# A change to a kernel

A Trainium2 kernel in raw Bass. Each change is traced through the code before it is run; then its result is given, and at the end why.

## The inputs

The reference program's inputs, by name, type and shape:

~~~text
x: float32 [100000, 128]
src: int32 [25000]
dst: int32 [25000]
edge_attr_50: float32 [25000, 50]
edge_weight: float32 [25000]
L0_gnn_W_n2m: float32 [128, 64]
L0_gnn_W_edge: float32 [50, 64]
L0_gnn_W_q: float32 [64, 64]
L0_gnn_b_q: float32 [64]
L0_gnn_W_k: float32 [64, 64]
L0_gnn_b_k: float32 [64]
L0_gnn_W_v: float32 [64, 64]
L0_gnn_b_v: float32 [64]
L0_gnn_W_e: float32 [64, 64]
L0_gnn_W_skip: float32 [64, 64]
L0_gnn_b_skip: float32 [64]
L0_gnn_W_beta: float32 [192, 1]
L0_gnn_W_m2n: float32 [64, 128]
L1_gnn_w1: float32 [128, 128]
L1_gnn_w2: float32 [128, 128]
L1_gnn_b: float32 [128]
~~~

## The kernel

This version passes the check below. Parts that the changes do not touch are left out, as marked.

~~~python
from contextlib import ExitStack
import concourse.bass as bass
from concourse import mybir
F32 = mybir.dt.float32
BF16 = mybir.dt.bfloat16
I32 = mybir.dt.int32
ALU = mybir.AluOpType
ACT = mybir.ActivationFunctionType
AX_X = mybir.AxisListType.X
P = 128
D = 128
DM = 64
R = 50
H = 4
C = DM // H
NJ = 4
GN = NJ * P
U = 4
EPS = 1e-5
TOP = 88.0
FAR = 1e38
NZ = 3
NP = 1
QSCALE = 1.0 / C ** 0.5
def wait(eng, sem, value):
    if not (isinstance(value, int) and value <= 0):
        eng.wait_ge(sem, value)
def live(k, lag, n):
    return not isinstance(k, int) or 0 <= k - lag < n
def back(k, u, it, lag):
    return k - lag, (u - lag) % U, it + (u - lag) // U
def uses(n, slot):
    return -(-(n - slot) // U)
def run_steps(eng, n, lag, step):
    first, whole = max(1, -(-lag // U)), (n - 1) // U
    for k in range(first * U):
        step(k, k % U, k // U)
    with eng.Fori(first, whole) as it:
        for u in range(U):
            step(it * U + u, u, it)
    for k in range(whole * U, n + lag):
        step(k, k % U, k // U)
def gnn_kernel(nc, x, xT, src, dst, ea, eaT, ew, w_n2mT, w_edgeT, w_q, b_q, w_k, b_k, w_v, b_v,
               w_e, w_skip, b_skip, w_beta, w_m2n, w_1, w_2, b_1, out):
    N = x.shape[0]
    E = src.shape[1]
    T = -(-E // (P * U)) * U
    EP = P * T
    G = -(-N // (GN * U)) * U
    assert G == T and G * GN - N < GN and EP - E < T
    VLAST = T - (EP - E)
    T2 = T // 2
    T4 = T // NJ
    G1 = T2 // 2
    GC = G1 + 8
    UV = 12
    h_tab = nc.dram_tensor("h_tab", (N, D), F32, kind="Internal").ap()
    h_two = nc.dram_tensor("h_two", (GC * GN, D), F32, kind="Internal").ap()
    hd_scr = nc.dram_tensor("hd_scr", (T2, P, 2 * D), F32, kind="Internal").ap()
    dst_tab = nc.dram_tensor("dst_s", (EP + 2, 1), I32, kind="Internal").ap()
    ea_s = nc.dram_tensor("ea_s", (EP, R), F32, kind="Internal").ap()
    ea_t = ea_s.rearrange("(p t) r -> p t r", p=P)
    eaT_s = nc.dram_tensor("eaT_s", (T2, R, 2 * P), F32, kind="Internal").ap()
    src_tab = nc.dram_tensor("src_s", (E, 1), I32, kind="Internal").ap()
    ew_tab = nc.dram_tensor("ew_s", (E, 1), F32, kind="Internal").ap()
    dst_s, src_s, ew_s = (tab.rearrange("n a -> a n") for tab in (dst_tab, src_tab, ew_tab))
    with ExitStack() as ctx:
        def sb(name, shape, dt=F32):
            return ctx.enter_context(nc.sbuf_tensor(name, shape, dt))
        def sem(name):
            return ctx.enter_context(nc.semaphore(name))
        pt = ctx.enter_context(nc.psum_tensor("pt", [P, 2, 512], F32))
        pk = ctx.enter_context(nc.psum_tensor("pk", [P, 2, 512], F32))
        pd = ctx.enter_context(nc.psum_tensor("pd", [P, 2, NJ, 256], F32))
# ... lines 75 to 78 left out
        agg = xdT_all
# ... lines 80 to 82 left out
        def scan_part(first, n):
            return scan_buf[:, H * first:H * (first + n)].rearrange("p (h t) -> p h t", h=H)
# ... lines 85 to 93 left out
        ew_t = sb("ew_t", [P, T])
        gidx = sb("gidx", [P, T, 2], I32)
        sidx = sb("sidx", [P, T], I32)
        ring_a = sb("ring_a", [P, U, D])
        ring_b = sb("ring_b", [P, U, D])
        pair = sb("pair", [P, 2, 2 * D])
        carg = pair[:, 0, 0:D]
        ea_in = sb("ea_in", [P, 1, R])
        q_sb = sb("q_sb", [P, 2, DM])
        prod = sb("prod", [P, 2, DM])
        o3 = sb("o3", [P, 2, 2 * DM])
        xg = sb("xg", [P, U, GN])
        hd_own = sb("hd_own", [P, 2 * D])
        hd2 = [ring_a[:, 0:2, :].rearrange("p a f -> p (a f)"), ring_a[:, 2:4, :].rearrange("p a f -> p (a f)"),
               ring_b[:, 2:4, :].rearrange("p a f -> p (a f)"), hd_own[:, :]]
        stats_b = sb("stats_b", [P, U, 2, 3])
        lv_b = sb("lv_b", [P, U, 2])
        rs_b = sb("rs_b", [P, U, 2])
        nb_b = sb("nb_b", [P, U, 2])
        xgT = scan_buf[:, 0:U * GN].rearrange("p (u n) -> p u n", u=U)
        hpre = sb("hpre", [P, U, GN])
        hpre_b = scan_buf[:, 2 * GN:4 * GN].rearrange("p (u n) -> p u n", u=U)
        hout_own = sb("hout", [P, 2, GN])
        hout = [hout_own[:, 0, :], hout_own[:, 1, :],
                scan_buf[:, U * GN:(U + 1) * GN], scan_buf[:, (U + 1) * GN:(U + 2) * GN]]
        idx2 = sb("idx2", [P, U, 2], I32)
# ... lines 120 to 126 left out
        def rs_of(ju, i):
            return rs[:, ju, i // 2, i % 2:i % 2 + 1]
        def nb_of(ju, i):
            return nb[:, ju, i // 2, i % 2:i % 2 + 1]
        def mean_of(ju, i):
            return stats[:, ju, i // 2, i % 2, 1:2]
        ident = sb("ident", [P, P])
# ... lines 134 to 137 left out
        r_o = sb("r_o", [P, 2, 2 * D + 1])
        r_c = sb("r_c", [DM, D + 1])
        ones3 = sb("ones3", [P, P], BF16)
# ... lines 141 to 144 left out
        bias_z4 = bias3[:, 2 * D + 1:3 * D + 1].rearrange("p (a n) -> p a n", a=1).to_broadcast([P, NJ, D])
# ... lines 146 to 166 left out
        CH = EP // 8
# ... lines 168 to 183 left out
        S = {n: sem(n) for n in (
            "w_in", "fill_e", "pad_in", "ea_cp", "z_cp", "edge_in", "edge_in2", "padded", "id0", "id1", "fills", "gp_fill", "wprod", "wcopy",
            "rows", "r_o", "rows_in", "dsteps", "issued", "drops", "drop_in", "checked", "ordered",
            "g_all", "g_iota", "g_rank", "ranked", "g_one", "g_ea", "g_out", "g_back", "g_turn",
            "t_a", "xsT_a", "kv_a", "q_a", "v_a", "pr_a", "al_a",
            "mm_d1", "cl_d1", "em_d1", "ep_d1", "be_d1", "pre_d1", "bn_d1", "lv_d1", "rs_d1", "nb_d1", "na_d1",
            "sc", "sc_pe", "sc_act",
            "os_b1", "t_b1", "oT_b1", "mm_b1", "cl_b1", "em_b1", "xb_b1", "ep_b1", "be_b1", "pre_b1", "bn_b1",
            "lv_b1", "rs_b1", "h_b1", "na_b1",
            "h_cp", "agg_b2", "run_b2", "t_d2", "hT_d2", "mm_d2", "u_d2", "bn_d2", "lv_d2", "rs_d2", "out_d2", "na_d2",
            "ag_c", "t_c", "tc_c", "mm_c", "u_c", "bn_c", "lv_c", "rs_c", "z_c")}
        ring = {n: [sem(f"{n}{u}") for u in range(U)] for n in (
            "xs_in", "xd_in", "ea_in", "xg_in", "xgT_in", "h_st",
            "hd_st", "h_sc", "hs_in", "hg_in", "z_st", "hd_in", "z_sc")}
        last = T // U * 16
        n0 = N - GN
        def node0(g):
            return n0 if isinstance(g, int) and g == G - 1 else g * GN
        def rows_of(tab, g):
            b = node0(g)
            if isinstance(b, int):
                return tab[b:b + GN, :].rearrange("(p j) f -> p (j f)", j=NJ)
            return tab[bass.ds(b, GN), :].rearrange("(p j) f -> p (j f)", j=NJ)
        def store_group(eng, tab, st, j, ju):
            if isinstance(j, int) and j == G - 1:
                for q in range(U):
                    eng.wait_ge(ring[st][q], last - (16 if q == ju else 0))
            eng.dma_start(rows_of(tab, j), hout[ju]).then_inc(ring[st][ju], 16)
        val_row = val[:, :, :, :].rearrange("p h c t -> p (h c t)")
        hv_in = [sem(f"hv_in{i}") for i in range(UV)]
        def h_rows(g):
            if g < G1:
                return xg[:, g % U, :]
            i = (g - G1) % UV
            return val_row[:, i * GN:(i + 1) * GN]
        def h_sem(g):
            return ring["hg_in"][g % U] if g < G1 else hv_in[(g - G1) % UV]
        def h_uses(g):
            return 16 * (g // U + 1) if g < G1 else 16 * ((g - G1) // UV + 1)
        def bank_of(g):
            return (g - G1 + 1) % 2 if g >= G1 else 0
        block = ctx.enter_context(nc.Block())
        @block.sync
        def _(sp):
# ... lines 228 to 239 left out
            sp.dma_start(ew_t[0:P - 1, :], ew[0:1, 0:(P - 1) * T].rearrange("a (p t) -> (a p) t", t=T))\
                .then_inc(S["edge_in"], 16)
            sp.dma_start(ew_t[P - 1:P, 0:VLAST], ew[0:1, (P - 1) * T:E]).then_inc(S["edge_in"], 16)
            sp.wait_ge(S["drops"], 1)
            sp.dma_start(drop_row, drop_p).then_inc(S["drop_in"], 16)
            sp.wait_ge(S["rows"], 1)
            for i in range(3):
                sp.dma_start(bias3[i:i + 1, :], brow_b[0:1, i, :]).then_inc(S["rows_in"], 16)
            sp.wait_ge(S["r_o"], 1)
            sp.dma_start(r_o[DM:P, 1, :], r_o[0:DM, 0, :]).then_inc(S["rows_in"], 16)
            sp.wait_ge(S["ea_cp"], 16)
            sp.wait_ge(S["ordered"], 1)
            def step_a(k, u, it):
                if live(k, 0, T):
                    if u % 2 == 0:
                        wait(sp, S["kv_a"], k - 2)
                        sp.dma_start(pair[0:R, u // 2, :], eaT_s[k // 2, :, :] if isinstance(k, int)
                                     else eaT_s[bass.ds(it * 2 + u // 2, 1), :, :].rearrange("a r n -> (a r) n"))\
                            .then_inc(ring["ea_in"][u // 2], 16)
                    wait(sp, S["pre_d1"], k - U + 1)
                    sp.dma_start(xg[:, u, :], rows_of(x, k)).then_inc(ring["xg_in"][u], 16)
                    wait(sp, S["mm_d1"], k - U + 1)
                    sp.dma_start(xgT[:, u, :], xT[k, :, :] if isinstance(k, int)
                                 else xT[bass.ds(k, 1), :, :].rearrange("a p n -> (a p) n"))\
                        .then_inc(ring["xgT_in"][u], 16)
                if live(k, 2 * U, T):
                    j, ju, _ = back(k, u, it, 2 * U)
                    wait(sp, S["na_d1"], j + 1)
                    store_group(sp, h_tab, "h_st", j, ju)
            run_steps(sp, T, 2 * U, step_a)
            for q in range(U):
                sp.wait_ge(ring["h_st"][q], last)
            def load_h(g):
                if U <= g < G1:
                    sp.wait_ge(S["u_d2"], g - U + 1)
                elif g >= G1 + UV:
                    sp.wait_ge(S["u_d2"], g - UV + 1)
                if g == G1:
                    sp.wait_ge(S["os_b1"], T2)
                if g == GC:
                    for q in range(U):
                        sp.wait_ge(ring["h_sc"][q], 32 * uses(T2, q))
                sp.dma_start(h_rows(g), rows_of(h_two if g < GC else h_tab, g)).then_inc(h_sem(g), 16)
            for g in range(GC):
                sp.dma_start(rows_of(h_two, g), rows_of(h_tab, g)).then_inc(S["h_cp"], 16)
            sp.wait_ge(S["h_cp"], 16 * GC)
            sp.wait_ge(S["mm_d1"], G)
# ... lines 287 to 289 left out
            for s in range(T2 + 5):
                j, g = s - 5, s // 2 + 2
                if j >= 0:
                    sp.wait_ge(S["h_b1"], j + 1)
                    sp.wait_ge(S["na_b1"], j + 1)
                    sp.dma_start(hd_scr[j, :, :], hd2[j % U]).then_inc(ring["hd_st"][j % U], 16)
                if s % 2 == 1 and U <= g < G1:
                    load_h(g)
            for g in range(G1, G):
                load_h(g)
            for q in range(U):
                sp.wait_ge(ring["hd_st"][q], 16 * uses(T2, q))
            for q in range(T4):
                u = q % U
                if q >= U:
                    sp.wait_ge(S["u_c"], q - U + 1)
                sp.dma_start(xg[:, u, :].rearrange("p (a n) -> p a n", a=2),
                             hd_scr[2 * q:2 * q + 2, :, :].rearrange("a p n -> p a n"))\
                    .then_inc(ring["hd_in"][u], 16)
            for q in range(U):
                sp.wait_ge(ring["z_st"][q], last)
                sp.wait_ge(ring["z_sc"][q], NJ * 16 * uses(T4, q))
        @block.gpsimd
        def _(gp):
            gp.memset(ident[:, :], 0.0).then_inc(S["id0"], 1)
            gp.wait_ge(S["id0"], 1)
            gp.affine_select(out=ident[:, :], in_=ident[:, :], compare_op=ALU.not_equal, fill=1.0, base=0,
# ... lines 317 to 319 left out
            with gp.If(unsorted > 0):
                gp.wait_ge(S["z_cp"], 16)
                gp.wait_ge(S["ea_cp"], 16)
                gp.dma_start(dst_all.bitcast(I32), dst_s[0:1, 1:EP + 1].to_broadcast([P, EP])).then_inc(S["g_all"], 16)
                gp.iota(jrow.bitcast(I32), [[1, CH]], base=0, channel_multiplier=0).then_inc(S["g_iota"], 1)
                gp.iota(eidx.bitcast(I32), [[1, T]], base=0, channel_multiplier=T).then_inc(S["g_iota"], 1)
                gp.memset(ea_in[:, 0, :], 0.0).then_inc(S["g_one"], 1)
                gp.wait_ge(S["g_one"], 1)
                gp.wait_ge(S["ranked"], 1)
# ... lines 329 to 358 left out
                gp.dma_start(ew_t[0:P - 1, :], ew_s[0:1, 0:(P - 1) * T].rearrange("a (p t) -> (a p) t", t=T))\
                    .then_inc(S["g_back"], 16)
                gp.dma_start(ew_t[P - 1:P, 0:VLAST], ew_s[0:1, (P - 1) * T:E]).then_inc(S["g_back"], 16)
                for i, shift in enumerate((1, 0, 2)):
                    gp.dma_start(d_int[i], dst_s[0:1, shift:shift + EP].rearrange("a (p t) -> (a p) t", t=T))\
                        .then_inc(S["g_back"], 16)
                with gp.Fori(0, T2) as q:
                    for i in range(2):
# ... lines 367 to 369 left out
                        gp.dma_start(eaT_s[bass.ds(q, 1), :, i * P:(i + 1) * P].rearrange("a r p -> p (a r)"),
                                     ea_in[:, 0, :], allow_slow_non_contiguous=True).then_inc(S["g_turn"], 16)
                        gp.wait_ge(S["g_turn"], q * 64 + (32 * i + 32))
                gp.wait_ge(S["g_back"], 7 * 16)
# ... lines 374 to 376 left out
            for k in range(T):
# ... lines 378 to 380 left out
                gp.indirect_dma_start(out=ring_a[:, u, :], out_offset=None, in_=x[:, :],
                                      in_offset=bass.IndirectOffsetOnAxis(ap=gidx[:, k, 0:1], axis=0))\
                    .then_inc(ring["xs_in"][u], 16)
                gp.indirect_dma_start(out=ring_b[:, u, :], out_offset=None, in_=x[:, :],
                                      in_offset=bass.IndirectOffsetOnAxis(ap=gidx[:, k, 1:2], axis=0))\
                    .then_inc(ring["xd_in"][u], 16)
            for q in range(U):
                gp.wait_ge(ring["h_st"][q], last)
            gp.wait_ge(S["h_cp"], 16 * GC)
            for k in range(T2):
                u = k % U
                gp.wait_ge(S["h_b1"], k + 1)
                gp.wait_ge(S["na_b1"], k + 1)
                for i in range(2):
                    gp.indirect_dma_start(out=h_tab[:, :],
                                          out_offset=bass.IndirectOffsetOnAxis(ap=sidx[:, 2 * k + i:2 * k + i + 1], axis=0),
                                          in_=hd2[u][:, i * D:(i + 1) * D], in_offset=None, bounds_check=top_row,
                                          oob_is_err=False).then_inc(ring["h_sc"][u], 16)
            for q in range(U):
                gp.wait_ge(ring["h_sc"][q], 32 * uses(T2, q))
            gp.wait_ge(S["t_a"], T)
            gp.wait_ge(S["mm_b1"], T2)
            for q in range(U):
                gp.wait_ge(ring["hd_st"][q], 16 * uses(T2, q))
            for k in range(T + 3):
                if k < T:
                    u = k % U
                    if k >= U:
                        gp.wait_ge(S["agg_b2"], k - U + 1)
                    gp.indirect_dma_start(out=ring_a[:, u, :], out_offset=None, in_=h_tab[:, :],
                                          in_offset=bass.IndirectOffsetOnAxis(ap=gidx[:, k, 0:1], axis=0))\
                        .then_inc(ring["hs_in"][u], 16)
                j = k - 3
                if j >= 0:
                    gp.wait_ge(ring["hs_in"][j % U], 16 * (j // U + 1))
                    gp.tensor_tensor(agg[:, j, :], ring_a[:, j % U, :], ew_t[:, j:j + 1].to_broadcast([P, D]),
                                     ALU.mult).then_inc(S["agg_b2"], 1)
            for q in range(U):
                gp.wait_ge(ring["z_st"][q], last)
                gp.wait_ge(ring["hs_in"][q], last)
            for k in range(T):
                q, i = k // NJ, k % NJ
                if i == 0:
                    gp.wait_ge(S["z_c"], q + 1)
                gp.indirect_dma_start(out=out[:, :],
                                      out_offset=bass.IndirectOffsetOnAxis(ap=sidx[:, k:k + 1], axis=0),
                                      in_=hout[q % U][:, i * D:(i + 1) * D], in_offset=None, bounds_check=top_row,
                                      oob_is_err=False).then_inc(ring["z_sc"][q % U], 16)
        @block.tensor
        def _(pe):
            pe.wait_ge(S["w_in"], 16 * 16)
            pe.matmul(pk[:, 0, 0:3 * DM], n2mT, kvq_w, start=True, stop=True).then_inc(S["wprod"], 1)
            pe.matmul(pk[0:R, 1, 0:DM], edgeT, e_w, start=True, stop=True).then_inc(S["wprod"], 1)
            pe.matmul(pt[0:DM, 0, 0:P], skip_w, n2mT, start=True, stop=True).then_inc(S["wprod"], 1)
            pe.wait_ge(S["wcopy"], 2)
            pe.matmul(pt[:, 1, 0:D + 1], wnsT, r_c[:, :], start=True, stop=True).then_inc(S["wprod"], 1)
            pe.matmul(pd[0:1, 0, 0, 0:D + 1], bskip, r_c[:, :], start=True, stop=True).then_inc(S["wprod"], 1)
            pe.wait_ge(S["wcopy"], 5)
            pe.wait_ge(S["rows_in"], 4 * 16)
            pe.wait_ge(S["id1"], 1)
            for k in range(T + 1):
                if k > 0:
                    j = k - 1
                    pe.wait_ge(S["xsT_a"], j + 1)
                    pe.wait_ge(ring["ea_in"][j // 2 % 2], 16 * (j // 4 + 1))
                    if j > 1:
                        pe.wait_ge(S["v_a"], j - 1)
# ... lines 448 to 453 left out
                if k < T:
                    u = k % U
                    pe.wait_ge(ring["xs_in"][u], 16 * (k // U + 1))
                    pe.wait_ge(ring["xd_in"][u], 16 * (k // U + 1))
                    if k > 1:
                        pe.wait_ge(S["xsT_a"], k - 1)
                    pe.transpose(pt[:, u % 2, 0:P], ring_b[:, u, :], ident[:, :])
                    pe.transpose(pt[:, u % 2, P:2 * P], ring_a[:, u, :], ident[:, :]).then_inc(S["t_a"], 1)
                    pe.wait_ge(ring["xgT_in"][u], 16 * (k // U + 1))
                    if k > 1:
                        pe.wait_ge(S["pre_d1"], k - 1)
                    for b in range(2):
                        pe.matmul(pd[:, u % 2, 2 * b:2 * b + 2, 0:D + 1], ones3[:, :], bias_x2,
                                  start=True, stop=False)
                        for j in (2 * b, 2 * b + 1):
                            mm = pe.matmul(pd[:, u % 2, j, 0:D + 1], xgT[:, u, j * P:(j + 1) * P], w_sx[:, 0:D + 1],
                                           start=False, stop=j % 2 == 1)
                    mm.then_inc(S["mm_d1"], 1)
            pe.wait_ge(S["sc"], 1)
            pe.transpose(pt[0:H, 0, 0:P], sum_a[:, 0:H], ident[:, :])
            pe.transpose(pt[0:H, 0, P:2 * P], sum_b[:, 0:H], ident[:, :]).then_inc(S["sc_pe"], 1)
            pe.wait_ge(S["sc"], 2)
            pe.transpose(pt[:, 1, 0:H], cumT[0:H, 0:P], ident[0:H, 0:H]).then_inc(S["sc_pe"], 1)
            pe.wait_ge(S["sc"], 4)
            pe.transpose(pt[0:DM + H, 0, 0:P], sum_a[:, 0:DM + H], ident[:, :])
            pe.transpose(pt[0:DM + H, 0, P:2 * P], sum_b[:, 0:DM + H], ident[:, :]).then_inc(S["sc_pe"], 1)
            pe.wait_ge(S["sc"], 5)
            pe.transpose(pt[:, 1, 0:DM + H], cumT[0:DM + H, 0:P], ident[0:DM + H, 0:DM + H]).then_inc(S["sc_pe"], 1)
            pe.wait_ge(S["sc"], 6)
            def b1_turn(k):
                pe.wait_ge(S["os_b1"], k + 1)
                if k > 0:
                    pe.wait_ge(S["oT_b1"], k)
                pe.transpose(pt[:, 1, 0:P], o3[:, k % 2, :], ident[:, :]).then_inc(S["t_b1"], 1)
            def b1_product(j):
                pe.wait_ge(S["oT_b1"], j + 1)
                if j > 1:
                    pe.wait_ge(S["pre_b1"], j - 1)
                for i in range(2):
                    o = pd_bank[:, j % 2, i, 0:2 * D + 1]
                    pe.matmul(o, ones3[:, :], bias3[:, 0:2 * D + 1], start=True, stop=False)
                    pe.matmul(o, xdT_all[:, 2 * j + i, :], w_sx[:, :], start=False, stop=False)
                    mm = pe.matmul(o, ring_b[:, j % 2, :], r_o[:, i, :], start=False, stop=True)
                mm.then_inc(S["mm_b1"], 1)
            def d2_turn(g):
                pe.wait_ge(h_sem(g), h_uses(g))
                if g == G1:
                    pe.wait_ge(S["oT_b1"], T2)
                elif 0 < g <= G1 + 1:
                    pe.wait_ge(S["hT_d2"], g if g < G1 else g - 1)
                elif g > 0:
                    pe.wait_ge(S["hT_d2"], g - 1)
                for i in range(NJ):
                    mm = pe.transpose(pt[:, bank_of(g), i * P:(i + 1) * P], h_rows(g)[:, i * D:(i + 1) * D], ident[:, :])
                mm.then_inc(S["t_d2"], 1)
            def d2_product(g):
                pe.wait_ge(S["hT_d2"], g + 1)
                if g > 1:
                    pe.wait_ge(S["u_d2"], g - 1)
                pe.matmul(pk[:, g % 2, :].rearrange("p (j f) -> p j f", j=NJ), ones3[:, :], bias_z4,
                          start=True, stop=False)
                for i in range(NJ):
                    mm = pe.matmul(pk[:, g % 2, i * D:(i + 1) * D], xgT[:, g % 2, i * P:(i + 1) * P],
                                   w1_sb[:, :], start=False, stop=i == NJ - 1)
                mm.then_inc(S["mm_d2"], 1)
            b1_turn(0)
            for s in range(T2):
                if s + 1 < T2:
                    b1_turn(s + 1)
                b1_product(s)
                if s % 2 == 0:
                    d2_turn(s // 2)
                    if s > 0:
                        d2_product(s // 2 - 1)
            for g in range(G1, G + 1):
                if g < G:
                    d2_turn(g)
                d2_product(g - 1)
            pe.wait_ge(S["u_d2"], G)
            pe.wait_ge(S["sc"], 7)
            pe.transpose(pt[:, 0, 0:P], sum_a, ident[:, :])
            pe.transpose(pt[:, 0, P:2 * P], sum_b, ident[:, :]).then_inc(S["sc_pe"], 1)
            pe.wait_ge(S["sc"], 8)
            pe.transpose(pt[:, 1, 0:D], cumT[:, 0:P], ident[:, :]).then_inc(S["sc_pe"], 1)
            for k in range(T4 + 1):
                if k < T4:
                    u = k % 2
                    pe.wait_ge(ring["hd_in"][k % U], 16 * (k // U + 1))
                    if k > 1:
                        pe.wait_ge(S["tc_c"], k - 1)
                    for i in range(NJ):
                        pe.transpose(pd_bank[:, u, 0, i * P:(i + 1) * P], xg[:, k % U, i * D:(i + 1) * D], ident[:, :])
                    pe.wait_ge(S["ag_c"], k + 1)
                    for i in range(NJ):
                        mm = pe.transpose(pd_bank[:, u, 1, i * P:(i + 1) * P], agg[:, NJ * k + i, :], ident[:, :])
                    mm.then_inc(S["t_c"], 1)
                if k > 0:
                    j = k - 1
                    pe.wait_ge(S["tc_c"], j + 1)
                    if j > 1:
                        pe.wait_ge(S["u_c"], j - 1)
                    pe.matmul(pk[:, j % 2, :].rearrange("p (j f) -> p j f", j=NJ), ones3[:, :], bias_z4,
                              start=True, stop=False)
                    for i in range(NJ):
                        o = pk[:, j % 2, i * D:(i + 1) * D]
                        pe.matmul(o, xgT[:, j % 2, i * P:(i + 1) * P], w1_sb[:, :], start=False, stop=False)
                        mm = pe.matmul(o, xgT[:, 2 + j % 2, i * P:(i + 1) * P], w2_sb[:, :], start=False,
                                       stop=i == NJ - 1)
                    mm.then_inc(S["mm_c"], 1)
        def inv_std(act, spread, per, log_v, r, mv_sem, lv_sem, rs_sem, j):
            wait(act, mv_sem, j + 1)
            act.activation(log_v, spread, ACT.Ln, bias=eps_c[:, 0:1], scale=per).then_inc(lv_sem, 1)
            wait(act, lv_sem, j + 1)
            act.activation(r, log_v, ACT.Exp, scale=-0.5).then_inc(rs_sem, 1)
        def exp_minus(act, e, logit, cl_sem, em_sem, j):
            act.activation(e, logit, ACT.Relu, bias=top_c[:, 0:1]).then_inc(cl_sem, 1)
            wait(act, cl_sem, j + 1)
            act.activation(e, e, ACT.Exp, bias=top_c[:, 0:1], scale=-1.0).then_inc(em_sem, 1)
        eps_c = sb("eps_c", [P, 1])
        top_c = sb("top_c", [P, 1])
        @block.scalar
        def _(act):
# ... lines 576 to 594 left out
            act.wait_ge(S["wprod"], 3)
            act.activation(wnsT, pt[0:DM, 0, 0:P], ACT.Copy).then_inc(S["wcopy"], 1)
            act.wait_ge(S["wprod"], 4)
            act.activation(w_sx[:, 0:D + 1], pt[:, 1, 0:D + 1], ACT.Copy).then_inc(S["wcopy"], 1)
            act.wait_ge(S["id1"], 1)
            act.activation(w_sx[:, D + 1:2 * D + 1], ident[:, :], ACT.Copy).then_inc(S["wcopy"], 1)
            def scale_rows(ju, n, first=0):
                for i in range(first, n):
                    ins = act.activation(hout[ju][:, i * D:(i + 1) * D], hpre[:, ju, i * D:(i + 1) * D],
                                         ACT.Identity, bias=nb_of(ju, i), scale=rs_of(ju, i))
                return ins
            act.wait_ge(S["z_cp"], 16)
            def step_a(k, u, it):
                if live(k, 1, T):
                    j, ju, _ = back(k, u, it, 1)
                    wait(act, S["kv_a"], j + 1)
                    wait(act, S["pr_a"], j - 1)
                    kv = pk[:, ju % 2, DM:2 * DM].rearrange("p (h c) -> p h c", h=H)
                    vo = val[:, :, :, j] if isinstance(j, int) else \
                        val[:, :, :, bass.ds(j, 1)].rearrange("p h c a -> p h (c a)")
                    act.activation(vo, kv, ACT.Copy).then_inc(S["v_a"], 1)
                    act.activation(q_sb[:, ju % 2, :], pk[:, ju % 2, 2 * DM:3 * DM], ACT.Copy).then_inc(S["q_a"], 1)
                if live(k, 0, T):
                    wait(act, S["t_a"], k + 1)
                    wait(act, S["kv_a"], k)
                    act.activation((xT_two[:, k:k + 2, :] if isinstance(k, int) else xT_two[:, bass.ds(k, 2), :])
                                   .rearrange("p a n -> p (a n)"), pt[:, u % 2, 0:2 * P], ACT.Copy)\
                        .then_inc(S["xsT_a"], 1)
                    wait(act, S["mm_d1"], k + 1)
                    wait(act, S["pre_d1"], k - 1)
                    exp_minus(act, em[:, u % 2, :], pd[:, u % 2, :, D], S["cl_d1"], S["em_d1"], k)
                if live(k, 3, T):
                    g, gu, itg = back(k, u, it, 3)
                    wait(act, S["nb_d1"], g + 1)
                    wait(act, ring["h_st"][gu], 16 * itg)
                    scale_rows(gu, NJ - 1)
                if live(k, 1, T):
                    wait(act, S["bn_d1"], j + 1)
                    act.activation(lv[:, ju, :, :], stats[:, ju, :, :, 2], ACT.Ln, bias=eps_c[:, 0:1], scale=1.0 / D)\
                        .then_inc(S["lv_d1"], 1)
                if live(k, 3, T):
                    scale_rows(gu, NJ, NJ - 1).then_inc(S["na_d1"], 1)
                if live(k, 1, T):
                    wait(act, S["lv_d1"], j + 1)
                    act.activation(rs[:, ju, :, :], lv[:, ju, :, :], ACT.Exp, scale=-0.5).then_inc(S["rs_d1"], 1)
            run_steps(act, T, 3, step_a)
            act.wait_ge(S["sc"], 3)
            act.activation(decay[:, :, :], decay[:, :, :], ACT.Exp).then_inc(S["sc_act"], 1)
            act.activation(alpha[:, :, :], alpha[:, :, :], ACT.Exp).then_inc(S["sc_act"], 1)
            def b1_evict(k):
                act.wait_ge(S["t_b1"], k + 1)
                if k > 1:
                    act.wait_ge(S["mm_b1"], k - 1)
                act.activation(ring_b[:, k % 2, :], pt[:, 1, 0:P], ACT.Copy).then_inc(S["oT_b1"], 1)
            def b1_gate(j):
                act.wait_ge(S["mm_b1"], j + 1)
                if j > 1:
                    act.wait_ge(S["pre_b1"], j - 1)
                exp_minus(act, em[:, j % 2, 0:2], pd_bank[:, j % 2, :, D], S["cl_b1"], S["em_b1"], j)
                act.activation(pair[:, j % 2, :].rearrange("p (i f) -> p i f", i=2),
                               pd_bank[:, j % 2, :, D + 1:2 * D + 1], ACT.Copy).then_inc(S["xb_b1"], 1)
            def b1_rows(j):
                ju = j % U
                act.wait_ge(S["h_b1"], j + 1)
                if j >= U:
                    act.wait_ge(ring["h_sc"][ju], 32 * (j // U))
                    act.wait_ge(ring["hd_st"][ju], 16 * (j // U))
                for i in range(NP):
                    ins = act.activation(hd2[ju][:, i * D:(i + 1) * D], hpre_b[:, ju, i * D:(i + 1) * D],
                                         ACT.Identity, bias=nb_b[:, ju, i:i + 1], scale=rs_b[:, ju, i:i + 1])
                ins.then_inc(S["na_b1"], 1)
            def d2_evict(g):
                act.wait_ge(S["t_d2"], g + 1)
                if g > 1:
                    act.wait_ge(S["mm_d2"], g - 1)
                act.activation(xgT[:, g % 2, :], pt[:, bank_of(g), :], ACT.Copy).then_inc(S["hT_d2"], 1)
            def d2_rows(g):
                act.wait_ge(S["out_d2"], g + 1)
                if g >= U:
                    act.wait_ge(ring["z_st"][g % U], 16 * (g // U))
                scale_rows(g % U, NZ).then_inc(S["na_d2"], 1)
            def d2_store(g):
                act.wait_ge(S["na_d2"], g + 1)
                store_group(act, out, "z_st", g, g % U)
            def d2_spread(g):
                inv_std(act, stats[:, g % U, :, :, 2], 1.0 / D, lv[:, g % U, :, :], rs[:, g % U, :, :],
                        S["bn_d2"], S["lv_d2"], S["rs_d2"], g)
            act.wait_ge(S["sc"], 6)
            b1_evict(0)
            for s in range(T2 + 3):
                if s + 1 < T2:
                    b1_evict(s + 1)
                if s < T2:
                    b1_gate(s)
                if 0 <= s - 3:
                    b1_rows(s - 3)
                if 0 <= s - 1 < T2:
                    j = s - 1
                    inv_std(act, stats_b[:, j % U, :, 2], 1.0 / D, lv_b[:, j % U, :], rs_b[:, j % U, :],
                            S["bn_b1"], S["lv_b1"], S["rs_b1"], j)
                g = s // 2
                if s < T2 and s % 2 == 0:
                    d2_evict(g)
                    if g >= 4:
                        d2_rows(g - 4)
                    if g >= 5:
                        d2_store(g - 5)
# ... lines 702 to 711 left out
            for k in range(T4 + 3):
# ... lines 713 to 716 left out
                if k < T4:
# ... lines 718 to 721 left out
                    act.activation(xgT[:, u, :], pd_bank[:, u, 0, :], ACT.Copy)
                    act.activation(xgT[:, 2 + u, :], pd_bank[:, u, 1, :], ACT.Copy).then_inc(S["tc_c"], 1)
        @block.vector
        def _(dve):
            chain = [0]
            s_ch = sem("chain")
            def link(ins):
                chain[0] += 1
                ins.then_inc(s_ch, 1)
                dve.wait_ge(s_ch, chain[0])
# ... lines 732 to 736 left out
            dve.memset(s_int, 0)
            dve.memset(ew_t[:, :], 0.0).then_inc(S["fill_e"], 1)
            dve.memset(bias3[:, :], 0.0)
            dve.memset(eps_c[:, :], EPS)
# ... lines 741 to 751 left out
            dve.tensor_scalar(r_o[0:DM, 0, 0:D], m2n_w, -1.0, None, ALU.mult)
            dve.tensor_tensor(r_o[0:DM, 0, D:D + 1], beta_w[:, 0:1], beta_w[:, 2:3], ALU.add).then_inc(S["r_o"], 1)
            dve.tensor_tensor(r_c[:, D:D + 1], beta_w[:, 1:2], beta_w[:, 2:3], ALU.subtract).then_inc(S["wcopy"], 1)
            dve.wait_ge(S["drop_in"], 16)
# ... lines 756 to 812 left out
            def pair_stats(ju, pairs):
                for i in range(pairs):
                    two = hpre[:, ju, 2 * i * D:2 * (i + 1) * D].rearrange("p (j f) -> p f j", j=2)
                    ins = dve.bn_stats(stats[:, ju, i, :, :].rearrange("p j s -> p (j s)"), two)
                return ins
            def neg_mean(ju, pairs):
                return dve.scalar_tensor_tensor(out=nb[:, ju, 0:pairs, :], in0=stats[:, ju, 0:pairs, :, 1],
                                                scalar=-1.0, in1=rs[:, ju, 0:pairs, :], op0=ALU.mult, op1=ALU.mult)
            def normalise(to, pieces, ju, n, first=0):
                for i in range(first, n):
                    ins = dve.tensor_scalar(to(i), pieces(i), mean_of(ju, i), rs_of(ju, i),
                                            ALU.subtract, ALU.mult)
                return ins
# ... lines 826 to 927 left out
            def b1_gather_o(k):
                if k > 1:
                    dve.wait_ge(S["t_b1"], k - 1)
                dve.tensor_tensor(o3[:, k % 2, :].rearrange("p (i h c) -> p h c i", i=2, h=H),
                                  val[:, :, :, 2 * k:2 * k + 2],
                                  alpha[:, :, 2 * k:2 * k + 2].rearrange("p h (a i) -> p h a i", a=1)
                                  .to_broadcast([P, H, C, 2]), ALU.mult).then_inc(S["os_b1"], 1)
            def b1_mix(j):
                ju = j % U
                dve.wait_ge(S["em_b1"], j + 1)
                dve.tensor_scalar(ep[:, j % 2, 0:2], em[:, j % 2, 0:2], 1.0, None, ALU.add).then_inc(S["ep_b1"], 1)
                dve.wait_ge(S["ep_b1"], j + 1)
                dve.reciprocal(beta[:, j % 2, 0:2], ep[:, j % 2, 0:2]).then_inc(S["be_b1"], 1)
                dve.wait_ge(S["xb_b1"], j + 1)
                if j >= U:
                    dve.wait_ge(S["h_b1"], j - U + 1)
                    dve.wait_ge(S["na_b1"], j - U + 1)
                dve.wait_ge(S["be_b1"], j + 1)
                for i in range(2):
                    ins = dve.scalar_tensor_tensor(out=hpre_b[:, ju, i * D:(i + 1) * D], in0=pd_bank[:, j % 2, i, 0:D],
                                                   scalar=beta[:, j % 2, i:i + 1],
                                                   in1=pair[:, j % 2, i * D:(i + 1) * D], op0=ALU.mult, op1=ALU.add)
                ins.then_inc(S["pre_b1"], 1)
                dve.wait_ge(S["pre_b1"], j + 1)
                dve.bn_stats(stats_b[:, ju, :, :].rearrange("p j s -> p (j s)"),
                             hpre_b[:, ju, :].rearrange("p (j f) -> p f j", j=2)).then_inc(S["bn_b1"], 1)
            def b1_rows(j):
                ju = j % U
                dve.wait_ge(S["rs_b1"], j + 1)
                dve.scalar_tensor_tensor(out=nb_b[:, ju, :], in0=stats_b[:, ju, :, 1], scalar=-1.0, in1=rs_b[:, ju, :],
                                         op0=ALU.mult, op1=ALU.mult)
                if j >= U:
                    dve.wait_ge(ring["h_sc"][ju], 32 * (j // U))
                    dve.wait_ge(ring["hd_st"][ju], 16 * (j // U))
                for i in range(NP, 2):
                    ins = dve.tensor_scalar(hd2[ju][:, i * D:(i + 1) * D], hpre_b[:, ju, i * D:(i + 1) * D],
                                            stats_b[:, ju, i, 1:2], rs_b[:, ju, i:i + 1], ALU.subtract, ALU.mult)
                ins.then_inc(S["h_b1"], 1)
            def run_sum(t):
                dve.wait_ge(S["agg_b2"], t + 1)
                if t > 1:
                    dve.wait_ge(S["run_b2"], t - 1)
                if t > 0:
                    dve.scalar_tensor_tensor(out=agg[:, t, :], in0=agg[:, t - 1, :], scalar=same[:, t:t + 1],
                                             in1=agg[:, t, :], op0=ALU.mult, op1=ALU.add).then_inc(S["run_b2"], 1)
            def d2_relu(j):
                ju = j % U
                if j >= U:
                    dve.wait_ge(S["out_d2"], j - U + 1)
                    dve.wait_ge(S["na_d2"], j - U + 1)
                dve.wait_ge(S["mm_d2"], j + 1)
                dve.wait_ge(h_sem(j), h_uses(j))
                dve.scalar_tensor_tensor(out=hpre[:, ju, :], in0=pk[:, j % 2, :], scalar=0.0, in1=h_rows(j),
                                         op0=ALU.max, op1=ALU.add).then_inc(S["u_d2"], 1)
            def d2_rows(g):
                gu = g % U
                dve.wait_ge(S["rs_d2"], g + 1)
                neg_mean(gu, NJ // 2)
                if g >= U:
                    dve.wait_ge(ring["z_st"][gu], 16 * (g // U))
                normalise(lambda i: hout[gu][:, i * D:(i + 1) * D],
                          lambda i: hpre[:, gu, i * D:(i + 1) * D], gu, NJ, NZ).then_inc(S["out_d2"], 1)
            def d2_stats(j):
                dve.wait_ge(S["u_d2"], j + 1)
                pair_stats(j % U, NJ // 2).then_inc(S["bn_d2"], 1)
            b1_gather_o(0)
            b1_gather_o(1)
            for s in range(T2 + 2):
                if s + 2 < T2:
                    b1_gather_o(s + 2)
                if 0 <= s - 1 < T2:
                    b1_mix(s - 1)
                if 0 <= s - 2:
                    b1_rows(s - 2)
                g = s // 2
                if s < T2 and s % 2 == 0 and g >= 2:
                    d2_stats(g - 2)
                elif s < T2 and s % 2 == 1:
                    if g >= 1:
                        d2_relu(g - 1)
                    if g >= 3:
                        d2_rows(g - 3)
# ... lines 1010 to 1026 left out
            dve.tensor_copy(sum_a, agg[:, T - 1, :])
            dve.tensor_copy(sum_b, psame[:, T - 1:T].to_broadcast([P, D])).then_inc(S["sc"], 1)
            dve.wait_ge(S["sc_pe"], 5)
            dve.memset(cumT[:, 0:1], 0.0)
# ... lines 1031 to 1035 left out
            for k in range(T4 + 3):
# ... lines 1037 to 1043 left out
                if 0 <= j < T4:
                    dve.wait_ge(S["mm_c"], j + 1)
                    dve.wait_ge(ring["hd_in"][j % U], 16 * (j // U + 1))
                    if j >= U:
                        dve.wait_ge(S["z_c"], j - U + 1)
                    dve.scalar_tensor_tensor(out=hpre[:, j % U, :], in0=pk[:, j % 2, :], scalar=0.0,
                                             in1=xg[:, j % U, :], op0=ALU.max, op1=ALU.add).then_inc(S["u_c"], 1)
                if g >= 0:
                    dve.wait_ge(S["rs_c"], g + 1)
                    if g < U:
                        dve.wait_ge(ring["z_st"][g], last)
                    else:
                        dve.wait_ge(ring["z_sc"][g % U], NJ * 16 * (g // U))
                    normalise(lambda i: hout[g % U][:, i * D:(i + 1) * D],
                              lambda i: hpre[:, g % U, i * D:(i + 1) * D], g % U, NJ).then_inc(S["z_c"], 1)
# ... lines 1059 to 1061 left out
_OUT = ((100000, 128), "float32")
def kernel(**inputs):
# ... lines 1064 to 1089 left out
    args = {k: nc.dram_tensor(f"in_{k}", v.shape, _mybir.dt.from_np(v.dtype), kind="ExternalInput").ap()
            for k, v in arrays.items()}
    out = nc.dram_tensor("out_z", _OUT[0], _mybir.dt.from_np(_np.dtype(_OUT[1])), kind="ExternalOutput").ap()
# ... lines 1093 to 1096 left out
~~~

## The check

Each version is built for the chip and then run in the instruction-level simulator with its race detector on. The run must end, and the outputs must be finite and agree with the reference within bounds. A version can fail by a data race, a semaphore race, a deadlock, NaN or inf, wrong values, a read of memory that it has not written, or a refusal by the build. The simulator fills memory that was never written with NaN and refuses most reads of bytes that still belong to an earlier tile.

## Change 1, to the kernel above

~~~diff
--- before.py
+++ after.py
@@ -54,6 +54,7 @@
     G1 = T2 // 2
     GC = G1 + 8
     UV = 12
+    WARM = 9
     h_tab = nc.dram_tensor("h_tab", (N, D), F32, kind="Internal").ap()
     h_two = nc.dram_tensor("h_two", (GC * GN, D), F32, kind="Internal").ap()
     hd_scr = nc.dram_tensor("hd_scr", (T2, P, 2 * D), F32, kind="Internal").ap()
@@ -104,6 +105,8 @@
         o3 = sb("o3", [P, 2, 2 * DM])
         xg = sb("xg", [P, U, GN])
         hd_own = sb("hd_own", [P, 2 * D])
+        oT_own = sb("oT_own", [P, P])
+        oT = [ring_b[:, 0, :], ring_b[:, 1, :], oT_own[:, :]]
         hd2 = [ring_a[:, 0:2, :].rearrange("p a f -> p (a f)"), ring_a[:, 2:4, :].rearrange("p a f -> p (a f)"),
                ring_b[:, 2:4, :].rearrange("p a f -> p (a f)"), hd_own[:, :]]
         stats_b = sb("stats_b", [P, U, 2, 3])
@@ -193,9 +196,13 @@
             "h_cp", "agg_b2", "run_b2", "t_d2", "hT_d2", "mm_d2", "u_d2", "bn_d2", "lv_d2", "rs_d2", "out_d2", "na_d2",
             "ag_c", "t_c", "tc_c", "mm_c", "u_c", "bn_c", "lv_c", "rs_c", "z_c")}
         ring = {n: [sem(f"{n}{u}") for u in range(U)] for n in (
-            "xs_in", "xd_in", "ea_in", "xg_in", "xgT_in", "h_st",
-            "hd_st", "h_sc", "hs_in", "hg_in", "z_st", "hd_in", "z_sc")}
+            "xs_in", "xd_in", "xg_in", "xgT_in", "h_st",
+            "hd_st", "h_sc", "hg_in", "z_st", "hd_in", "z_sc")}
         last = T // U * 16
+        ring["ea_in"] = [sem(f"ea_in{i}") for i in range(2)]
+        UG = U + 2
+        GL = U
+        hs_in = [sem(f"hs_in{i}") for i in range(UG)]
         n0 = N - GN
         def node0(g):
             return n0 if isinstance(g, int) and g == G - 1 else g * GN
@@ -262,11 +269,7 @@
                     sp.dma_start(xgT[:, u, :], xT[k, :, :] if isinstance(k, int)
                                  else xT[bass.ds(k, 1), :, :].rearrange("a p n -> (a p) n"))\
                         .then_inc(ring["xgT_in"][u], 16)
-                if live(k, 2 * U, T):
-                    j, ju, _ = back(k, u, it, 2 * U)
-                    wait(sp, S["na_d1"], j + 1)
-                    store_group(sp, h_tab, "h_st", j, ju)
-            run_steps(sp, T, 2 * U, step_a)
+            run_steps(sp, T, 0, step_a)
             for q in range(U):
                 sp.wait_ge(ring["h_st"][q], last)
             def load_h(g):
@@ -402,22 +405,20 @@
             gp.wait_ge(S["mm_b1"], T2)
             for q in range(U):
                 gp.wait_ge(ring["hd_st"][q], 16 * uses(T2, q))
-            for k in range(T + 3):
+            for k in range(T + GL):
                 if k < T:
-                    u = k % U
-                    if k >= U:
-                        gp.wait_ge(S["agg_b2"], k - U + 1)
-                    gp.indirect_dma_start(out=ring_a[:, u, :], out_offset=None, in_=h_tab[:, :],
+                    if k >= UG:
+                        gp.wait_ge(S["agg_b2"], k - UG + 1)
+                    gp.indirect_dma_start(out=agg[:, k, :], out_offset=None, in_=h_tab[:, :],
                                           in_offset=bass.IndirectOffsetOnAxis(ap=gidx[:, k, 0:1], axis=0))\
-                        .then_inc(ring["hs_in"][u], 16)
-                j = k - 3
+                        .then_inc(hs_in[k % UG], 16)
+                j = k - GL
                 if j >= 0:
-                    gp.wait_ge(ring["hs_in"][j % U], 16 * (j // U + 1))
-                    gp.tensor_tensor(agg[:, j, :], ring_a[:, j % U, :], ew_t[:, j:j + 1].to_broadcast([P, D]),
+                    gp.wait_ge(hs_in[j % UG], 16 * (j // UG + 1))
+                    gp.tensor_tensor(agg[:, j, :], agg[:, j, :], ew_t[:, j:j + 1].to_broadcast([P, D]),
                                      ALU.mult).then_inc(S["agg_b2"], 1)
             for q in range(U):
                 gp.wait_ge(ring["z_st"][q], last)
-                gp.wait_ge(ring["hs_in"][q], last)
             for k in range(T):
                 q, i = k // NJ, k % NJ
                 if i == 0:
@@ -482,9 +483,9 @@
             pe.wait_ge(S["sc"], 6)
             def b1_turn(k):
                 pe.wait_ge(S["os_b1"], k + 1)
-                if k > 0:
-                    pe.wait_ge(S["oT_b1"], k)
-                pe.transpose(pt[:, 1, 0:P], o3[:, k % 2, :], ident[:, :]).then_inc(S["t_b1"], 1)
+                if k > 1:
+                    pe.wait_ge(S["oT_b1"], k - 1)
+                pe.transpose(pt[:, 1, k % 2 * P:(k % 2 + 1) * P], o3[:, k % 2, :], ident[:, :]).then_inc(S["t_b1"], 1)
             def b1_product(j):
                 pe.wait_ge(S["oT_b1"], j + 1)
                 if j > 1:
@@ -493,7 +494,7 @@
                     o = pd_bank[:, j % 2, i, 0:2 * D + 1]
                     pe.matmul(o, ones3[:, :], bias3[:, 0:2 * D + 1], start=True, stop=False)
                     pe.matmul(o, xdT_all[:, 2 * j + i, :], w_sx[:, :], start=False, stop=False)
-                    mm = pe.matmul(o, ring_b[:, j % 2, :], r_o[:, i, :], start=False, stop=True)
+                    mm = pe.matmul(o, oT[j % 3], r_o[:, i, :], start=False, stop=True)
                 mm.then_inc(S["mm_b1"], 1)
             def d2_turn(g):
                 pe.wait_ge(h_sem(g), h_uses(g))
@@ -517,9 +518,10 @@
                                    w1_sb[:, :], start=False, stop=i == NJ - 1)
                 mm.then_inc(S["mm_d2"], 1)
             b1_turn(0)
+            b1_turn(1)
             for s in range(T2):
-                if s + 1 < T2:
-                    b1_turn(s + 1)
+                if s + 2 < T2:
+                    b1_turn(s + 2)
                 b1_product(s)
                 if s % 2 == 0:
                     d2_turn(s // 2)
@@ -543,6 +545,9 @@
                         pe.wait_ge(S["tc_c"], k - 1)
                     for i in range(NJ):
                         pe.transpose(pd_bank[:, u, 0, i * P:(i + 1) * P], xg[:, k % U, i * D:(i + 1) * D], ident[:, :])
+                    for _ in range(WARM):
+                        pe.matmul(pt[:, 0, :].rearrange("p (j f) -> p j f", j=NJ), ones3[:, :], bias_z4,
+                                  start=True, stop=True)
                     pe.wait_ge(S["ag_c"], k + 1)
                     for i in range(NJ):
                         mm = pe.transpose(pd_bank[:, u, 1, i * P:(i + 1) * P], agg[:, NJ * k + i, :], ident[:, :])
@@ -637,15 +642,19 @@
                 if live(k, 1, T):
                     wait(act, S["lv_d1"], j + 1)
                     act.activation(rs[:, ju, :, :], lv[:, ju, :, :], ACT.Exp, scale=-0.5).then_inc(S["rs_d1"], 1)
-            run_steps(act, T, 3, step_a)
+                if live(k, 4, T):
+                    g, gu, _ = back(k, u, it, 4)
+                    wait(act, S["na_d1"], g + 1)
+                    store_group(act, h_tab, "h_st", g, gu)
+            run_steps(act, T, 4, step_a)
             act.wait_ge(S["sc"], 3)
             act.activation(decay[:, :, :], decay[:, :, :], ACT.Exp).then_inc(S["sc_act"], 1)
             act.activation(alpha[:, :, :], alpha[:, :, :], ACT.Exp).then_inc(S["sc_act"], 1)
             def b1_evict(k):
                 act.wait_ge(S["t_b1"], k + 1)
-                if k > 1:
-                    act.wait_ge(S["mm_b1"], k - 1)
-                act.activation(ring_b[:, k % 2, :], pt[:, 1, 0:P], ACT.Copy).then_inc(S["oT_b1"], 1)
+                if k > 2:
+                    act.wait_ge(S["mm_b1"], k - 2)
+                act.activation(oT[k % 3], pt[:, 1, k % 2 * P:(k % 2 + 1) * P], ACT.Copy).then_inc(S["oT_b1"], 1)
             def b1_gate(j):
                 act.wait_ge(S["mm_b1"], j + 1)
                 if j > 1:
@@ -681,11 +690,12 @@
                         S["bn_d2"], S["lv_d2"], S["rs_d2"], g)
             act.wait_ge(S["sc"], 6)
             b1_evict(0)
+            b1_evict(1)
             for s in range(T2 + 3):
-                if s + 1 < T2:
-                    b1_evict(s + 1)
                 if s < T2:
                     b1_gate(s)
+                if s + 2 < T2:
+                    b1_evict(s + 2)
                 if 0 <= s - 3:
                     b1_rows(s - 3)
                 if 0 <= s - 1 < T2:
@@ -990,11 +1000,11 @@
             def d2_stats(j):
                 dve.wait_ge(S["u_d2"], j + 1)
                 pair_stats(j % U, NJ // 2).then_inc(S["bn_d2"], 1)
-            b1_gather_o(0)
-            b1_gather_o(1)
+            for s in range(3):
+                b1_gather_o(s)
             for s in range(T2 + 2):
-                if s + 2 < T2:
-                    b1_gather_o(s + 2)
+                if s + 3 < T2:
+                    b1_gather_o(s + 3)
                 if 0 <= s - 1 < T2:
                     b1_mix(s - 1)
                 if 0 <= s - 2:
~~~

### Trace

1. Hunks in order.
- `WARM = 9` is a constant.
- `oT_own` [P, P] fp32 adds 512 bytes per partition. `oT` lists `ring_b` slots 0 and 1 and `oT_own`.
- The rings lose `ea_in` and `hs_in`. `ea_in` becomes 2 semaphores, `hs_in` becomes 6 (`UG`), and `GL` is 4.
- The sync queue drops the `h_tab` store, and its lag becomes 0.
- The Pool gathers now land in `agg[:, k, :]` and are multiplied in place.
- `b1_turn` alternates halves of `pt` bank 1 and waits one evict later. `b1_product` reads `oT[j % 3]`. PE turns run two ahead.
- Nine matmuls per `k` go into `pt[:, 0, :]`.
- ScalarE stores `h_tab` at lag 4, `b1_evict` uses three slots, and gate and evict swap places.
- VectorE gathers run three ahead.

2. Semaphores. The ring had 13·4 = 52. Now there are 11·4 + 2 + 6 = 52, so the count is unchanged. `ea_in` is indexed by `u // 2` (0, 1) on the load and by `j // 2 % 2` on PE, so two suffice. Every printed `hs_in` use was renamed or removed. The 512 added bytes are small and the total cannot be formed.

3. The `h_tab` store on ScalarE. N = 100000 and GN·U = 2048 give G = T = 196, so `whole` = 48. With lag 4, `first` = 1: steps 0..3 are static, 4..191 loop, 192..199 are the tail. Step 3 stores nothing, step 4 stores group 0, and step 199 stores 195. At 199 `j == G - 1` is an int. The waits there are h_st[0..2] ≥ 49·16 and h_st[3] ≥ 48·16. Groups 192, 193 and 194 were issued at 196..198, so these are met. Could the DMA read `hout` too early? `wait(act, S["na_d1"], g + 1)` is completion of the last piece, issued one step earlier, which closes it. Reuse: group g is scaled at step g+3 after h_st ≥ 16·itg, and group g-4 was stored at step g. No cycle.

4. Sync with lag 0: steps 0..3, the loop, then 192..195. Its loads wait on `pre_d1`, `mm_d1` and `kv_a`, which do not depend on the moved store. It still waits for all `h_st` at `last`. Closed.

5. Gathers into `agg`. `agg` is `xdT_all`, read by PE in `b1_product`. `gp.wait_ge(S["mm_b1"], T2)` precedes the first gather. For k = 6 the wait is agg_b2 ≥ 1, and multiply 0 was issued at iteration 4. For k = 195 it is agg_b2 ≥ 190, and multiply 189 was issued at iteration 193. Multiply j waits hs_in[j%6] ≥ 16·(j//6+1). The next DMA on that semaphore comes only after multiply j is complete, so one DMA at a time feeds each count. The in-place multiply has identical read and write patterns, each core on its own partitions. `run_sum(t)` waits agg_b2 ≥ t+1. The removed final `hs_in` waits are covered because every j waits its own gather. Closed.

6. WARM matmuls. The operands have the form of the existing bias product: 512 fp32 columns, one bank. Who last read `pt` bank 0? The last d2 evict is implied by `pe.wait_ge(S["u_d2"], G)`. The scan transposes in bank 0 are followed by `pe.wait_ge(S["sc"], 8)`. The reader of those transposes lies in left-out lines, but its result `cumT` is what PE transposes after `sc` 8. The later reader of `pt[:, 1, 0:D]` is in bank 1. No later printed code reads bank 0. Closed as far as printed.

7. The three `oT` slots. Slot 2 of `hd2` is `ring_b[:, 2:4]`, apart from slots 0 and 1. Evict 3 writes slot 0 after mm_b1 ≥ 1, when product 0 is done. Product j waits oT_b1 ≥ j+1. Evict k+2 after gate k waits mm_b1 ≥ k, already implied by the gate. Data in `oT` is ordered.

8. Deadlock in b1. Prologue: DVE gathers 0, 1, and gather 2 waits t_b1 ≥ 1. Turn 0 needs os_b1 ≥ 1. Middle trip s: PE turn s+2 needs os_b1 ≥ s+3 (DVE iteration s-1) and oT_b1 ≥ s+1 (evict s, ScalarE iteration s-2). ScalarE evict s+2 needs that turn, which precedes product s on PE. DVE gather s+3 needs t_b1 ≥ s+2, turn s+1, issued in PE iteration s-1. DVE mix s-1 needs gate s-1. Each edge points backwards. The last trips skip the extra turns, and `os_b1` and `oT_b1` still reach T2. d2 is unchanged in order: product g-1 on PE iteration 2g, relu g-1 on DVE iteration 2g+1. No cycle.

9. `o3` has two slots. Gather k waits t_b1 ≥ k-1, so turn k-2 has read it. Closed.

10. PSUM `pt` bank 1. `pt` is [P, 2, 512] fp32, so index 1 is one 2 KiB bank, and both halves (columns 0..127, 128..255) lie inside it. Before, turn k waited `oT_b1 >= k`, after evict k-1 had completed. Now `if k > 1: pe.wait_ge(S["oT_b1"], k - 1)` covers only evict k-2. Take k = 1: `b1_turn(1)` has no `oT_b1` wait. It needs only os_b1 ≥ 2, while `b1_evict(0)` starts at t_b1 ≥ 1 and reads `pt[:, 1, 0:P]`. PE writes `pt[:, 1, P:2P]` on the same 128 partitions. Does anything else order them? The PE stream between turn 0 and turn 1 has only the os_b1 wait, and os_b1 comes from VectorE gather 1, which needs no evict. Nothing orders them.

11. Middle trip, k = 10: turn 10 waits oT_b1 ≥ 9, meaning evict 8 is complete. Evict 9 may be reading columns 128..255 as turn 10 writes 0..127. Product 7, the preceding PE work, waits oT_b1 ≥ 8, and os_b1 ≥ 11 needs t_b1 ≥ 9. Neither implies evict 9. The bytes are disjoint, so a check of bytes alone would stay quiet. The Trainium skill's PSUM page says a TensorE write and a ScalarE read in one bank and quadrant collide even at disjoint columns, and that guarding must be by bank. The two halves share all four quadrants.

12. Does d2 add to it? `bank_of(g)` is 0 for g < G1. `d2_turn(G1)` uses bank 1 after oT_b1 ≥ T2, so that entry is guarded. The fault is confined to turn against evict.

13. Weighing. The moved store, the in-place gathers, the three-slot `oT` and the warm matmuls close on their waits. The open place is bank 1 of `pt`, where PE writes one half while ScalarE may read the other, from turn 1 onward. It is unordered by any semaphore and recurs across the b1 loop. The forecast is a PSUM bank conflict between `b1_turn(k)` and `b1_evict(k-1)`. The remaining doubt is whether the detector judges by bank or by bytes.

Verdict before the run: it fails with a data race (chance of passing: 33 in 100).

### Result

The version failed with a data race.

~~~text
PsumBankConflict: PSUM bank conflict (core 0): Activation READ(pt) and the earlier PE WRITE(pt) both use PSUM bank 1, partitions 0-31, and nothing orders them: the earlier instruction is PE instruction #2169 and engine Activation is only synchronized with PE instructions through #2168.
Prior Instruction I-8394 :  PE Matmult wait:S[os_b1]>=2 out=[dt.float32@pt_set+640:[[1024, 128], [1, 128]]] in=[dt.float32@ident_set:[[128, 128], [1, 128]], dt.float32@o3_set+128:[[256, 128], [1, 128]]] start_tensor_calc=True stop_tensor_calc=True is_transpose=True tile_size=(128, 128) tile_position=(0, 0)  update:S[t_b1]++1
Current Instruction I-13952 : ACT Activation wait:S[t_b1]>=1 out=[dt.float32@ring_b_set:[[512, 128], [1, 128]]] in=[dt.float32@pt_set+512:[[1024, 128], [1, 128]], 0, 1, 0] func=ActivationFunctionType.Copy  update:S[oT_b1]++1
~~~

## Trying a fix

Step 10 found this: PE #2169 is `b1_turn(1)`, waiting only `os_b1` ≥ 2 and writing `pt_set+640`, bank 1; the Activation is `b1_evict(0)`, waiting `t_b1` ≥ 1 and reading `pt_set+512`. This repair completes evict k-1 before turn k; the loosened `oT_b1` wait set it off.

~~~diff
--- before.py
+++ after.py
@@ -484,6 +484,6 @@
             def b1_turn(k):
                 pe.wait_ge(S["os_b1"], k + 1)
-                if k > 1:
-                    pe.wait_ge(S["oT_b1"], k - 1)
+                if k > 0:
+                    pe.wait_ge(S["oT_b1"], k)
                 pe.transpose(pt[:, 1, k % 2 * P:(k % 2 + 1) * P], o3[:, k % 2, :], ident[:, :]).then_inc(S["t_b1"], 1)
             def b1_product(j):
~~~

Turn k again follows evict k-1, and evict k waits for turn k, so bank 1 has one user at a time. The new risk is a cycle: turn s+2 needs evict s+1, which ScalarE issues after gate s-1, and that gate needs product s-1, issued earlier on PE. Every edge points backwards. No semaphore or byte is added. A fault hidden later, in the in-place gathers or the warm matmuls, is the remaining doubt. Chance of passing: 85 in 100.

The patched version passed the check.

The run confirms that restoring `oT_b1` ≥ k removes the fault, without a cycle; the patched version was not run on a chip. It cures the fault and adds no more order than one shared bank needs. It gives up the overlap of turn k with evict k-1, so the two column halves no longer buy anything. The two-ahead turns and three `oT` slots stay. No run tested those hunks alone.

## Why change 1 failed

The rule that decides is in the Trainium skill's PSUM page: a TensorE write and a ScalarE read must be kept apart by bank × quadrant, not by address. Before the change, `if k > 0: pe.wait_ge(S["oT_b1"], k)` protected these lines. That page measures such collisions as a hardware error with wrong read data, so a run on a chip meets the fault whenever the two accesses overlap in time.

The trace in hindsight. The forecast was right, and by the real cause. Step 10 decided it with k = 1, the very pair in the message; step 11 supplied the bank rule.

Step 6's scan readers rested on left-out lines. Step 4 is false where it says that the sync loads' waits "do not depend on the moved store". For k > 0, `mm_d1` of group k follows PE's wait for `xsT_a` ≥ k. ScalarE issues that copy in order behind earlier `h_st` waits, which only the moved stores satisfy. Those waits reach only to earlier stores, so the printed chain shows no cycle. The waits on `pre_d1` and `kv_a` rest on left-out lines.

The result settles step 13's doubt: the detector judges by bank. The patched version keeps the moved store, in-place gathers, three `oT` slots and WARM matmuls, so none of these fails the check.

To carry over. When a PSUM buffer is doubled by splitting one bank into column halves and the wait is loosened to match, check whether another engine can still be reading or writing the other half: bank and quadrant decide, not bytes.
